# A change to a kernel

A Trainium2 kernel in raw Bass. Each change is traced through the code before it is run; then its result is given, and at the end why.

## The inputs

From the reference program:

~~~python
kernel_name = 'mk_conv_preact_d2_conv_nchw256_r2_3f93f1'
~~~

The reference program's inputs, by name, type and shape:

~~~text
x: float32 [2, 128, 32, 32]
L0_conv_Wq: float32 [8, 16, 16]
L0_conv_bq: float32 [8, 16]
L0_conv_Wk: float32 [8, 16, 16]
L0_conv_bk: float32 [8, 16]
L0_conv_Wv: float32 [8, 16, 16]
L0_conv_bv: float32 [8, 16]
L0_conv_Wp: float32 [8, 16, 16]
L0_conv_bp: float32 [8, 16]
L1_conv_conv_w: float32 [128, 1, 7, 7]
L1_conv_conv_b: float32 [128]
L1_conv_ln_g: float32 [128]
L1_conv_ln_b: float32 [128]
L1_conv_w1: float32 [128, 512]
L1_conv_b1: float32 [512]
L1_conv_w2: float32 [512, 128]
L1_conv_b2: float32 [128]
~~~

## The kernel

This version passes the check below. Parts that the changes do not touch are left out, as marked.

~~~python
from contextlib import ExitStack
import concourse.bass as bass
from concourse import mybir
F32 = mybir.dt.float32
BF16 = mybir.dt.bfloat16
F32R = mybir.dt.float32r
ACT = mybir.ActivationFunctionType
ALU = mybir.AluOpType
AX = mybir.AxisListType
P = 128
B = 2
HEADS, D = 8, 16
SIDE = 32
N = SIDE * SIDE
T = B * HEADS
NT = N // P
HALF = N // 2
PARTS = 2
TERMS = 3
STACK = TERMS * D
ROWS = STACK + PARTS
# ... lines 22 to 25 left out
SCALE = float(D) ** -0.5
VW = 32
PR = 4
KS = 7
PAD = KS // 2
WIDE = SIDE + 2 * PAD
PADDED = WIDE * WIDE
SHIFTS = 4
CG = P // SHIFTS
GROUPS = P // CG
SPAN = 2
# ... lines 37 to 44 stand in the diff
PIECES = ((0, 0, N), (1, 0, HALF), (1, HALF, N))
OUTPUTS = PIECES[:-1] + ((1, HALF, HALF + N // 4), (1, HALF + N // 4, N))
SPLIT = tuple(max(SIDE // 2, SIDE // 2 + n - 1 - PAD) for n in PE_ROWS)
TOP = tuple(n + PAD for n in SPLIT)
GN_EPS = 1e-5
LN_EPS = 1e-6
(C_GROUP, C_WQ, C_WK) = range(0, 3 * P, P)
(V_BQ, V_BK, V_BP, V_CB, V_G, V_B, V_B2, V_B1) = range(3 * P, 3 * P + 8)
C_SOON = V_B1 + FC
# ... lines 54 to 68 stand in the diff
        t, j = divmod(n, NT)
        uses += [("half", n, c) for c in range(2)]
        if j == TURN_AT:
            uses.append(("turn", t))
# ... lines 73 to 75 left out
def rows_of(t):
    return t // 2 % 2 * GROUP_ROWS
def cell_of(t):
    return (t // 4 * 2 + t % 2) % CELLS * N
# ... lines 80 to 86 stand in the diff
    with ExitStack() as ctx:
        def sb(name, shape, dt=F32):
            return ctx.enter_context(nc.sbuf_tensor(name, shape, dt))
        def sem(name):
            return ctx.enter_context(nc.semaphore(name))
        xs = sb("xs", [P, B, N])
# ... lines 93 to 95 left out
        bout = sb("bout", [P, 1])
# ... lines 97 to 101 left out
        diag = sb("diag", [P, N])
        va = sb("va", [P, T * NT * VW])
        pr = sb("pr", [P, PR, N])
        mx = sb("mx", [P, 2, NT])
        mparts = sb("mparts", [P, 2, PARTS * NT], F32R)
# ... lines 107 to 114 stand in the diff
        xr = sb("xr", [P, GROUPS, PADDED + SHIFTS])
        wt = sb("wt", [P, TAPS, CG])
        gn_tiles = [[sb(f"gn{k}_{n}", [P, m]) for n, m in (("stats", 12), ("chan", 2), ("dev", 1), ("spread", 1),
                                                           ("vareps", 1), ("rstd", 1), ("mean", 1))]
# ... lines 119 to 122 left out
        zeros = sb("zeros", [P, NT])
# ... lines 124 to 130 left out
        ps = ctx.enter_context(nc.psum_tensor("ps", [P, 8, HALF], F32))
# ... lines 132 to 135 left out
        def bank(*use):
            return ps[:, bank_of[use], :]
        def mt_of(s):
# ... lines 139 to 151 stand in the diff
        yn = yc2
        hid = [halves[0].rearrange("p (f n) -> p f n", f=FC), pr]
        fin = [oc[:, b, :] for b in range(B)]
        lower = ps[:, 4:6, :].rearrange("p a n -> p (a n)")
        upper = ps[:, 6:8, :].rearrange("p a n -> p (a n)")
        projected = [sm, [upper, lower]]
        conv_out = sm[0]
        centred = sm[1]
        mlp_out = lower
# ... lines 161 to 171 left out
        ident = w[:, C_ID:C_ID + P]
        centre = w[:, C_CENTRE:C_CENTRE + P]
        group = w[:, C_GROUP:C_GROUP + P]
        ones = w[:, C_ONES:C_ONES + P]
        def vec(c, n=1):
            return w[:, c:c + n]
        def image(tile):
            return tile.rearrange("p (a c) -> p a c", c=SIDE)
        def window(k, tap):
            _, lo, hi = PIECES[k]
            dy, dx = tap // KS, tap % KS
            return xpad[:, 0:PADDED].rearrange("p (a c) -> p a c", c=WIDE)[
                :, lo // SIDE + dy:hi // SIDE + dy, dx:dx + SIDE]
        def weight(tap):
            return w[:, C_CONV + tap:C_CONV + tap + 1]
        made = {}
        def S(name, b=None):
            full = name if b is None else f"{name}_{b}"
            if full not in made:
                made[full] = sem(full)
            return made[full]
# ... lines 193 to 203 left out
        ot_ready = sem("ot_ready")
        rd_ready = sem("rd_ready")
        ot_done = sem("ot_done")
        block = ctx.enter_context(nc.Block())
        def gn_out(n, k):
            where = bank(("mean", "var")[k]) if n == B else mi
            return where[:, GN_AT + 2 * n + k:GN_AT + 2 * n + k + 1]
        def gn_half(v, n, c, source, *arrived):
# ... lines 212 to 217 stand in the diff
        def gn_spread(v, n):
            _, chan, dev, spread, _, _, mean = gn_tiles[n]
            v.wait_ge(S("gn_mean"), n + 1)
            v.wait_ge(S("gn_chan"), n + 1)
            nc.vector.tensor_copy(mean[:, :], gn_out(n, 0)).then_inc(S("gn_mean2"), 1)
            v.wait_ge(S("gn_mean2"), n + 1)
            nc.vector.tensor_tensor(dev[:, :], chan[:, 0:1], mean[:, :], ALU.subtract).then_inc(S("gn_dev"), 1)
            v.wait_ge(S("gn_dev"), n + 1)
            nc.vector.scalar_tensor_tensor(out=spread[:, :], in0=dev[:, :], scalar=dev[:, 0:1], in1=chan[:, 1:2],
                                           op0=ALU.mult, op1=ALU.add).then_inc(S("gn_spread"), 1)
        def gn_vareps(v, n):
            v.wait_ge(S("gn_var"), n + 1)
            nc.vector.tensor_scalar(gn_tiles[n][4][:, :], gn_out(n, 1), GN_EPS, None, ALU.add)\
                .then_inc(S("gn_ve"), 1)
        def gn_apply(v, n, source, dest, done):
            rs, mean = gn_tiles[n][5:7]
            v.wait_ge(S("gn_rstd"), n + 1)
            nc.vector.tensor_scalar(dest, source, mean[:, 0:1], rs[:, 0:1],
                                    ALU.subtract, ALU.mult).then_inc(done, 1)
# ... lines 237 to 240 left out
        def gn_pe_var(t, n):
            t.wait_ge(S("gn_spread"), n + 1)
            nc.tensor.matmul(gn_out(n, 1), group, gn_tiles[n][3][:, :], start=True, stop=True)\
                .then_inc(S("gn_var"), 1)
        def gn_pool(g, n):
            ve, rs = gn_tiles[n][4:6]
            g.wait_ge(S("gn_ve"), n + 1)
            nc.gpsimd.tensor_tensor(rs[:, :], ve[:, :], power[:, 0:1], ALU.pow).then_inc(S("gn_rstd"), 1)
        def stack(queue, i, t, n):
            order, dst = ((Q_ORDER, qs), (K_ORDER, ks))[i]
            queue.wait_ge(S(f"part{i}{n}", t // HEADS), 2 - t // HEADS)
            h = t % HEADS
            for g in range(TERMS):
                if order[g] == n:
# ... lines 255 to 260 stand in the diff
                cols = slice(c * HALF, (c + 1) * HALF)
                sp.dma_start(xs[:, 0, cols], x[0][:, cols]).then_inc(S(f"x_half{c}"), 16)
            sp.dma_start(w[:, 0:C_SOON], wpack[:, 0:C_SOON]).then_inc(S("w_soon"), 16)
            sp.dma_start(xs[:, 1, :], x[1]).then_inc(S("x_1"), 16)
            sp.dma_start(w[:, C_SOON:C_END], wpack[:, C_SOON:C_END]).then_inc(S("w"), 16)
            sp.dma_start(bv[:, :], bvrow.rearrange("a p -> p a")).then_inc(S("bv"), 16)
            for n in range(PARTS):
                stack(sp, 0, 0, n)
            sp.wait_ge(S("part11", 0), 2)
            for n in range(PARTS):
                stack(sp, 0, 1, n)
            sp.wait_ge(S("minus"), 1)
# ... lines 273 to 281 left out
            sp.dma_start(w1s[:, :], w1).then_inc(S("w12"), 16)
            sp.dma_start(w2s[:, :, :], w2.rearrange("(f p) c -> p f c", p=P)).then_inc(S("w12"), 16)
            def row_max(s):
                sp.wait_ge(mt_done, s + 1)
# ... lines 286 to 288 left out
            def next_stack(t):
                if t not in (2, 3, 4, 6):
                    sp.wait_ge(st_ready, 2 * NT * (last_in_cell(t) + 1))
                for n in range(PARTS):
                    stack(sp, 0, t, n)
                    stack(sp, 1, t, n)
            def ends(b, h):
                return ((0, TOP[b] * WIDE), (TOP[b] * WIDE, (SIDE + PE_ROWS[b] - 1) * WIDE))[h]
# ... lines 297 to 330 stand in the diff
            sp.wait_ge(S("out"), 16 * len(OUTPUTS))
        @block.gpsimd
        def _(g):
            nc.gpsimd.memset(power[:, :], -0.5).then_inc(S("power"), 1)
            nc.gpsimd.memset(zeros[:, :], 0.0).then_inc(S("power"), 1)
# ... lines 336 to 338 left out
            nc.gpsimd.memset(va[:, :].rearrange("p (t v) -> p t v", v=VW)[:, :, D:D + 1], 1.0).then_inc(S("va0"), 1)
# ... lines 340 to 344 left out
            def split_max(s):
                r = s % 2
                if s >= 2:
                    g.wait_ge(mt_ready, s - 1)
                g.wait_ge(max_done, NT * s + NT)
                high, low = (mparts[:, r, n * NT:(n + 1) * NT] for n in range(PARTS))
                nc.gpsimd.tensor_copy(high, mx[:, r, :]).then_inc(m_step, 1)
                g.wait_ge(m_step, 2 * s + 1)
                nc.gpsimd.tensor_tensor(low, mx[:, r, :], high, ALU.subtract).then_inc(m_step, 1)
# ... lines 354 to 362 left out
            nc.gpsimd.memset(xpad[:, :], 0.0).then_inc(S("xpad0"), 1)
            nc.gpsimd.tensor_tensor(
                wt[:, :, :], w[:, C_TAPS:C_CONV].rearrange("p (m a) -> p m a", a=1).broadcast_to([P, TAPS, CG]),
                w[:, C_MASK:C_MASK + CG].rearrange("p (a c) -> p a c", a=1).broadcast_to([P, TAPS, CG]),
# ... lines 367 to 372 stand in the diff
                    if k == 0:
                        g.wait_ge(S("xpad", 0), 2)
                        nc.gpsimd.tensor_scalar(image(acc_pool), window(0, tap), weight(tap), 0.0, ALU.mult, ALU.add)\
                            .then_inc(S("pool_tap"), 1)
                    else:
                        g.wait_ge(S("pool_tap"), k)
                        nc.gpsimd.tensor_scalar(image(product), window(0, tap), weight(tap), 0.0, ALU.mult, ALU.add)\
                            .then_inc(S("pool_product"), 1)
                        g.wait_ge(S("pool_product"), k)
                        nc.gpsimd.tensor_tensor(acc_pool, acc_pool, product, ALU.add).then_inc(S("pool_tap"), 1)
            def ln_pow(k):
# ... lines 384 to 400 stand in the diff
            ln_pow(2)
        @block.scalar
        def _(a):
            a.wait_ge(S("power"), 2)
            nc.scalar.activation(loaded[:, :], zeros[:, 0:1], ACT.Exp).then_inc(S("loaded"), 1)
            a.wait_ge(S("w_soon"), 16)
            a.wait_ge(S("va0"), 2)
            def values(b):
                a.wait_ge(S("projv", b), 1)
                for c in range(2):
                    for j in range(4):
                        last = nc.scalar.activation(
# ... lines 413 to 415 left out
                last.then_inc(S("va", b), 1)
# ... lines 417 to 421 left out
            for i in range(2):
                for c in range(2):
                    a.wait_ge(S(f"proj{i}", 0), c + 1)
                    cols = slice(c * HALF, (c + 1) * HALF)
# ... lines 426 to 431 left out
            for i in range(2):
                a.wait_ge(S(f"proj{i}", 1), 2)
# ... lines 434 to 436 left out
                    .then_inc(S(f"copied{i}"), 1)
            copy_max(0)
            values(1)
# ... lines 440 to 446 stand in the diff
                    n = NT * t + j
                    for c in range(2):
                        a.wait_ge(st_ready, 2 * n + c + 1)
                        if c == 0 and n >= PR:
                            a.wait_ge(pv_done, n - PR + 1)
                        nc.scalar.activation(pr[:, n % PR, c * HALF:(c + 1) * HALF], bank("half", n, c), ACT.Exp,
                                             scale=SCALE).then_inc(exp_done, 1)
                    if j == 0 and t:
                        copy_u(t - 1)
                    if j == TURN_AT and t + 1 < T:
                        copy_max(t + 1)
                        if t:
                            copy_turned(t - 1)
                    if j in also:
                        also[j]()
            def copy_turned(t):
# ... lines 463 to 471 stand in the diff
                nc.scalar.activation(sq[b][:, lo:hi], centred[:, lo:hi], ACT.Square).then_inc(S("sq"), 1)
# ... lines 473 to 480 stand in the diff
                b, lo, hi = PIECES[k]
                for f in range(first, end):
                    a.wait_ge(S("hid"), FC * k + f + 1)
                    a.wait_ge(S("b1"), 1)
# ... lines 485 to 494 stand in the diff
            ln_square(2)
            ln_centred(2)
            gelus(1, 2)
            gelus(2)
        @block.vector
        def _(v):
            def low_part(i, c):
                v.wait_ge(S(f"part{i}0", 0), c + 1)
                cols = slice(c * HALF, (c + 1) * HALF)
# ... lines 504 to 524 left out
            nc.vector.tensor_tensor(bout[:, :], mi[:, GN_AT + 4 * B:GN_AT + 4 * B + 1], vec(V_BP), ALU.add)\
                .then_inc(S("bout"), 1)
# ... lines 527 to 531 left out
            def normalise(t):
                r = t % 2
                if t < T - 2:
# ... lines 535 to 546 stand in the diff
                    if j == TURN_AT and t:
                        normalise(t - 1)
                    if j in also:
                        also[j]()
            def residual(c):
                v.wait_ge(S("projp", 0), c + 1)
# ... lines 553 to 559 stand in the diff
                sums = image(acc[b][:, first:end])
                for n in range(lo, DVE_TAPS[b] if hi is None else min(hi, DVE_TAPS[b])):
                    tap = PE_TAPS[b] + n
                    if n == 0:
# ... lines 564 to 586 stand in the diff
            def ln_eps(k):
                v.wait_ge(S("ln_turned"), k + 1)
                nc.vector.tensor_scalar(vareps[:, k, 0:tiles(k)], var_turned(k), LN_EPS, None, ALU.add)\
                    .then_inc(S("ln_ve"), 1)
            def ln_diag(k):
                v.wait_ge(S("ln_rstd"), k + 1)
                if k:
                    v.wait_ge(S("scale"), k)
                nc.vector.tensor_tensor(
# ... lines 596 to 598 left out
                    .then_inc(S("diag"), 1)
            def ln_apply(k):
                b, lo, hi = PIECES[k]
                v.wait_ge(S("scale"), k + 1)
                v.wait_ge(S("yc"), k + 1)
                nc.vector.tensor_tensor(yn[:, b, lo:hi], yc[b][:, lo:hi], scale_out(k)[:, 0:hi - lo], ALU.mult)\
                    .then_inc(S("yn"), 1)
# ... lines 606 to 664 stand in the diff
            ln_copy(2)
            ln_eps(2)
            ln_diag(2)
# ... lines 668 to 671 left out
        def _(t_):
            def project(b, i, lo=0, hi=2):
                t_.wait_ge(S("xn", b), 1)
                if b:
                    t_.wait_ge(*((S("va", 0), 1) if i else (S("bout"), 1)))
                for c in range(lo, hi):
                    last = nc.tensor.matmul(projected[b][i][:, c * HALF:(c + 1) * HALF], vec(C_WQ + i * P, P),
                                            xn[:, b, c * HALF:(c + 1) * HALF], start=True, stop=True)
                    last.then_inc(S(f"proj{i}", b), 1)
# ... lines 681 to 695 left out
            def keep_busy(n):
                for _ in range(n):
                    nc.tensor.matmul(pv, warm[:, 0:P], warm[:, :], start=True, stop=True)
# ... lines 699 to 710 left out
            def scores(k, c):
# ... lines 712 to 718 left out
                last = nc.tensor.matmul(sm[k % 2][:, c * HALF:(c + 1) * HALF],
# ... lines 720 to 722 left out
                if c == 1:
                    last.then_inc(s_ready, 1)
            def free(*use):
# ... lines 726 to 731 left out
                elif kind == "turn":
                    t_.wait_ge(mt_done, min(of[0] + 2, T))
                    if T - 1 > of[0] > 0:
# ... lines 735 to 742 stand in the diff
                    t_.wait_ge(S("gn_mean2"), B + 1)
                elif kind == "var":
                    t_.wait_ge(S("gn_ve"), B + 1)
# ... lines 746 to 756 stand in the diff
                if j == 0 and c == 0:
                    t_.wait_ge(s_mrow[t % 2], 16 * (t // 2 + 1))
                rows = slice(rows_of(t), rows_of(t) + ROWS)
                nc.tensor.matmul(bank("half", n, c), ks[rows, cell_of(t) + j * P:cell_of(t) + (j + 1) * P],
                                 qs[rows, cell_of(t) + c * HALF:cell_of(t) + (c + 1) * HALF],
                                 start=True, stop=True).then_inc(st_ready, 1)
            def times_v(n):
# ... lines 764 to 767 left out
                for q in range(4):
                    last = nc.tensor.matmul(out_v[q * VW:(q + 1) * VW, :], va[:, n * VW:(n + 1) * VW],
                                            pr[:, n % PR, 2 * P * q:2 * P * (q + 1)],
                                            start=(j == 0), stop=(j == NT - 1))
                last.then_inc(pv_done, 1)
# ... lines 773 to 777 left out
            def head(t, also=()):
                for j in range(NT):
                    n = NT * t + j
                    both_scores(n)
# ... lines 782 to 788 stand in the diff
                        finish(*FINISH[t, j])
                    if j % 2 == 0 and n:
                        times_v(n - 2)
                        times_v(n - 1)
                    for at, function, *arguments in also:
                        if at == j:
# ... lines 795 to 807 stand in the diff
                    gn_pe_mean(t_, B)
                elif kind == "var":
                    gn_pe_var(t_, B)
# ... lines 811 to 833 left out
            t_.wait_ge(S("kones"), 32)
            t_.wait_ge(S("va", 1), 1)
            for t in range(T - 2):
# ... lines 837 to 843 stand in the diff
                for m in range(lo, hi):
                    dy, e = m // SPAN, m % SPAN
                    at = (dy + half * SIDE // 2) * WIDE + e * SHIFTS
                    for g in range(GROUPS):
                        rows = xr[:, g, at:at + SIDE // 2 * WIDE].rearrange("p (a c) -> p a c", c=WIDE)
                        last = nc.tensor.matmul(conv_out[g * CG:(g + 1) * CG, half * HALF:(half + 1) * HALF],
                                                wt[:, g * KS * SPAN + m, :], rows[:, :, 0:SIDE],
                                                start=(m == 0), stop=(m == PE_RUNS[b] - 1))
                if hi == PE_RUNS[b]:
                    last.then_inc(S(f"conv{half}", b), 1)
            def first_bias():
                t_.wait_ge(S("w12"), 32)
                t_.wait_ge(max_done, NT * T)
                for f in range(FC):
                    last = nc.tensor.matmul(sm[1][:, f:f + 1], w1s[:, f * P:(f + 1) * P], vec(V_B), start=True, stop=True)
                last.then_inc(S("lnb"), 1)
# ... lines 860 to 886 left out
            def ln_scale(k):
                t_.wait_ge(S("diag"), k + 1)
                t_.wait_ge(*((S("yn"), 2) if k == 2 else (S("yc"), k + 1)))
                for c in range(len(banks(k))):
                    last = nc.tensor.matmul(scale_out(k)[:, c * HALF:(c + 1) * HALF], ones,
                                            diag[:, c * HALF:(c + 1) * HALF], start=True, stop=True)
                last.then_inc(S("scale"), 1)
            def mlp(k, f, c=None):
                b = PIECES[k][0]
                if f == 0:
                    t_.wait_ge(S("yn"), k + 1)
                    t_.wait_ge(S("w1g"), 1)
                elif f >= 2:
                    t_.wait_ge(S("gelu"), FC * k + f - 1)
                for n, cols in enumerate(banks(k)):
                    if c is None or c == n:
                        last = nc.tensor.matmul(sm[f % 2][:, cols], w1g[:, f * P:(f + 1) * P],
                                                yn[:, b, cols], start=True, stop=True)
                if c != 0:
                    last.then_inc(S("hid"), 1)
            def mlp_down(k, f):
                b = PIECES[k][0]
                t_.wait_ge(S("gelu"), FC * k + f + 1)
                if f == 0:
# ... lines 911 to 917 stand in the diff
                if f == FC - 1:
                    last.then_inc(S("mlp"), 1)
# ... lines 920 to 950 stand in the diff
            centre_out(1)
            conv(1, 1, 2, 4)
            ln_var(1)
# ... lines 954 to 977 left out
def kernel(**inputs):
# ... lines 979 to 981 left out
    def get(name):
        return np.ascontiguousarray(inputs[name])
# ... lines 984 to 989 left out
    eye = np.eye(P, dtype=f32)
# ... lines 991 to 993 left out
    conv_w = get("L1_conv_conv_w").reshape(P, KS, KS)
    taps = np.zeros((SHIFTS, CG, GROUPS, KS, SPAN), conv_w.dtype)
    for s in range(SHIFTS):
# ... lines 997 to 1009 stand in the diff
        "bvrow": get("L0_conv_bv").reshape(1, P),
        "ones3": np.ones((PARTS, T * N), mybir.dt.np(BF16)),
        "w1": get("L1_conv_w1"),
# ... lines 1013 to 1021 left out
~~~

## The check

Each version is built for the chip and then run in the instruction-level simulator with its race detector on. The run must end, and the outputs must be finite and agree with the reference within bounds. A version can fail by a data race, a semaphore race, a deadlock, NaN or inf, wrong values, a read of memory that it has not written, or a refusal by the build. The simulator fills memory that was never written with NaN and refuses most reads of bytes that still belong to an earlier tile.

## Change 1, to the kernel above

~~~diff
--- before.py
+++ after.py
@@ -37,8 +37,8 @@
 TAPS = GROUPS * KS * SPAN
 HID = 4 * P
 FC = HID // P
-PE_RUNS = (7, 10)
-DVE_TAPS = (14, 14)
+PE_RUNS = (7, 9)
+DVE_TAPS = (12, 17)
 PE_TAPS = tuple(n // SPAN * KS + n % SPAN * SHIFTS for n in PE_RUNS)
 PE_ROWS = tuple(-(-n // SPAN) for n in PE_RUNS)
 POOL_TAPS = KS * KS - PE_TAPS[0] - DVE_TAPS[0]
@@ -54,15 +54,17 @@
 (C_WV, C_WP, C_ID, C_CENTRE, C_MEAN, C_ONES, C_MASK) = range(C_SOON, C_SOON + 7 * P, P)
 C_TAPS = C_MASK + CG
 C_CONV = C_TAPS + TAPS
-C_END = C_CONV + KS * KS
+C_DEN = C_CONV + KS * KS
+C_LAST = C_DEN + P
+C_END = C_LAST + P
 AHEAD = 2 * NT - 3
 LATER = 2
 UT_AT = 128
 GN_AT = 384
 TURN_AT = 4
 BANKS = (4, 5, 7)
-FINISH = {(HEADS, 6): ("oc", 0), (HEADS + 1, 0): ("oc", 1), (HEADS + 1, 6): ("proj", 0), (HEADS + 2, 0): ("proj", 1),
-          (HEADS + 2, 6): ("mean",), (HEADS + 3, 0): ("var",)}
+LAST = (HEADS - 1) * D
+FINISH = {(HEADS + 1, 0): ("proj", 0), (HEADS + 1, 2): ("proj", 1), (T - 2, 5): ("mean",), (T - 1, 0): ("var",)}
 def uses_of_banks():
     uses = []
     for n in range(T * NT):
@@ -80,7 +82,7 @@
 def last_in_cell(t):
     return max(s for s in range(t) if rows_of(s) == rows_of(t) and cell_of(s) == cell_of(t))
 def build(nc, x, wpack, bvrow, ones3, w1, w2, out):
-    pad_dram = nc.dram_tensor("pad_dram", (B, P, PADDED + SHIFTS), F32, kind="Internal").ap()
+    pad_dram = nc.dram_tensor("pad_dram", (P, PADDED + SHIFTS), F32, kind="Internal").ap()
     uses = uses_of_banks()
     bank_of = {use: BANKS[n % len(BANKS)] for n, use in enumerate(uses)}
     previous = {use: uses[n - len(BANKS)] for n, use in enumerate(uses) if n >= len(BANKS)}
@@ -107,8 +109,11 @@
         mrows = sb("mrows", [PARTS * NT, 2, P], F32R)
         u = sb("u", [P, 2, 2 * P])
         us = sb("us", [P, 2, 2 * P])
-        rden = sb("rden", [P, 2, 4, 2])
-        ot = sb("ot", [P, NT, T * D])
+        rden = sb("rden", [P, 2, 2 * P])
+        on = sb("on", [P, 2, 2 * P])
+        rowsums = sb("rowsums", [P, SIDE, KS])
+        inside = sb("inside", [P, N])
+        nshift = sb("nshift", [P, B])
         oc = sb("oc", [P, B, N])
         x1 = xs
         xpad = sb("xpad", [P, PADDED + SHIFTS])
@@ -139,13 +144,13 @@
             return (bank("turn", s - 1) if s else mi)[0:PARTS * NT, 0:P]
         def ut_of(t):
             return (bank("turn", t + 1) if t + 1 < T else mi)[:, UT_AT:UT_AT + 2 * P]
-        def otp_of(t):
-            return (us[:, t % 2, :] if t < T - 2 else ut_of(t)).rearrange("p (k q v) -> p q k v", q=4, v=VW)
+        def den_of(t):
+            return us[:, t % 2, :] if t < T - 2 else ut_of(t)
         halves = [hl[:, b, :, :, :].rearrange("p i r n -> p (i r n)").bitcast(F32) for b in range(B)]
         spare = halves[1]
         acc = [spare[:, b * N:(b + 1) * N] for b in range(B)]
-        acc_pool = spare[:, 2 * N:3 * N]
-        product = spare[:, 3 * N:4 * N]
+        acc_pool = halves[0][:, 0:N]
+        product = halves[0][:, N:2 * N]
         y = [xn[:, b, :] for b in range(B)]
         yc = [yc2[:, b, :] for b in range(B)]
         sq = y
@@ -212,6 +217,11 @@
             v.wait_ge(*arrived)
             nc.vector.bn_stats(gn_tiles[n][0][:, 6 * c:6 * c + 6],
                                source[:, c * HALF:(c + 1) * HALF]).then_inc(S("gn_stats"), 1)
+        def gn_shift(v, n):
+            rs, mean = gn_tiles[n][5:7]
+            v.wait_ge(S("gn_rstd"), n + 1)
+            nc.vector.tensor_scalar(nshift[:, n - B:n - B + 1], mean[:, 0:1], rs[:, 0:1], -1.0, ALU.mult, ALU.mult)\
+                .then_inc(S("gn_shift"), 1)
         def gn_aggregate(v, n):
             v.wait_ge(S("gn_stats"), 2 * n + 2)
             nc.vector.bn_aggr(gn_tiles[n][1][:, :], gn_tiles[n][0][:, :]).then_inc(S("gn_chan"), 1)
@@ -255,6 +265,9 @@
                     queue.dma_start(
                         dst[rows_of(t) + g * D:rows_of(t) + (g + 1) * D, cell_of(t):cell_of(t) + N].bitcast(F32),
                         hl[h * D:(h + 1) * D, t // HEADS, i, n, :].bitcast(F32)).then_inc(S("stack", t), 16)
+        inner = xpad[:, 0:PADDED].rearrange("p (a c) -> p a c", c=WIDE)[:, PAD:PAD + SIDE, PAD:PAD + SIDE]
+        def x1_rows(b, lo, hi):
+            return (image(x1[:, 0, :]) if b == 0 else inner)[:, lo // SIDE:hi // SIDE, :]
         @block.sync
         def _(sp):
             for c in range(2):
@@ -297,34 +310,48 @@
             def send_pad(b, h):
                 lo, hi = ends(b, h)
                 sp.wait_ge(S("xpad", b), h + 1)
-                sp.dma_start(pad_dram[b, :, lo + h * (SHIFTS - 1):hi + SHIFTS - 1],
+                sp.dma_start(pad_dram[:, lo + h * (SHIFTS - 1):hi + SHIFTS - 1],
                              xpad[:, lo + h * (SHIFTS - 1):hi + SHIFTS - 1]).then_inc(S(f"pad_sent{h}", b), 16)
             def fill(b, h):
                 lo, hi = ends(b, h)
                 sp.wait_ge(S(f"pad_sent{h}", b), 16)
-                if b and not h:
+                for s in range(SHIFTS):
+                    sp.dma_start(xr[s * CG:(s + 1) * CG, :, lo:hi],
+                                 pad_dram[:, lo + s:hi + s].rearrange("(g c) n -> c g n", c=CG))\
+                        .then_inc(S(f"rep{h}", b), 16)
+            def fill_directly(b, h):
+                lo, hi = ends(b, h)
+                sp.wait_ge(S("xpad", b), h + 1)
+                if h == 0:
                     sp.wait_ge(S("conv0", b - 1), 1)
                     sp.wait_ge(S("conv1", b - 1), 1)
                 for s in range(SHIFTS):
-                    sp.dma_start(xr[s * CG:(s + 1) * CG, :, lo:hi],
-                                 pad_dram[b, :, lo + s:hi + s].rearrange("(g c) n -> c g n", c=CG))\
-                        .then_inc(S(f"rep{h}", b), 16)
+                    for g in range(GROUPS):
+                        sp.dma_start(xr[s * CG:(s + 1) * CG, g, lo:hi], xpad[g * CG:(g + 1) * CG, lo + s:hi + s])\
+                            .then_inc(S(f"rep{h}", b), 16)
+            def collect(t):
+                b, h = divmod(t, HEADS)
+                sp.wait_ge(ot_done, t + 1)
+                for q in range(4):
+                    sp.dma_start(oc[h * D:(h + 1) * D, b, 2 * P * q:2 * P * (q + 1)], on[q * VW:q * VW + D, t % 2, :])\
+                        .then_inc(S("collected", t % 2), 16)
             row_max(0)
             for t in range(1, T):
                 row_max(t)
+                if t >= 2:
+                    collect(t - 2)
                 if t + 3 < T:
                     next_stack(t + 3)
-                if t == T - 4:
+                if t == T - 5:
                     send_pad(0, 0)
                     send_pad(0, 1)
+                elif t == T - 4:
+                    fill(0, 0)
                 elif t == T - 3:
-                    fill(0, 0)
-                elif t == T - 2:
                     fill(0, 1)
+            collect(T - 2)
             for h in range(2):
-                send_pad(1, h)
-            for h in range(2):
-                fill(1, h)
+                fill_directly(1, h)
             for k, (b, lo, hi) in enumerate(OUTPUTS):
                 sp.wait_ge(S("fin"), k + 1)
                 sp.dma_start(out[b][:, lo:hi], fin[b][:, lo:hi]).then_inc(S("out"), 16)
@@ -367,6 +394,29 @@
                 ALU.mult).then_inc(S("wt"), 1)
             g.wait_ge(S("w12"), 32)
             nc.gpsimd.tensor_scalar(w1g[:, :], w1s[:, :], vec(V_G), 0.0, ALU.mult, ALU.add).then_inc(S("w1g"), 1)
+            def add_in(n, to, what):
+                if n:
+                    g.wait_ge(S("inside"), n)
+                else:
+                    g.wait_ge(S("inside0"), 2)
+                nc.gpsimd.tensor_tensor(to, to, what, ALU.add).then_inc(S("inside"), 1)
+            def valid(d):
+                return max(0, PAD - d), min(SIDE, SIDE + PAD - d)
+            def taps_inside():
+                nc.gpsimd.memset(rowsums[:, :, :], 0.0).then_inc(S("inside0"), 1)
+                nc.gpsimd.memset(inside[:, :], 0.0).then_inc(S("inside0"), 1)
+                for d in range(KS):
+                    lo, hi = valid(d)
+                    add_in(d, rowsums[:, lo:hi, :],
+                           w[:, C_CONV + d * KS:C_CONV + (d + 1) * KS].rearrange("p (a d) -> p a d", a=1)
+                           .broadcast_to([P, hi - lo, KS]))
+                for d in range(KS):
+                    lo, hi = valid(d)
+                    add_in(KS + d, image(inside)[:, :, lo:hi], rowsums[:, :, d:d + 1].broadcast_to([P, SIDE, hi - lo]))
+            def pad_image():
+                g.wait_ge(S("xpad0"), 1)
+                g.wait_ge(S("x1", 0), 2)
+                nc.gpsimd.tensor_copy(inner, image(x1[:, 0, :])).then_inc(S("xpad", 0), 2)
             def conv_taps(lo, hi):
                 for k in range(lo, hi):
                     tap = PE_TAPS[0] + DVE_TAPS[0] + k
@@ -384,17 +434,22 @@
                 g.wait_ge(S("ln_ve"), k + 1)
                 nc.gpsimd.tensor_tensor(rstd[:, k, 0:tiles(k)], vareps[:, k, 0:tiles(k)], power[:, 0:tiles(k)],
                                         ALU.pow).then_inc(S("ln_rstd"), 1)
-            for s in range(2, T - 3):
+            split_max(2)
+            taps_inside()
+            for s in range(3, HEADS + 4):
                 split_max(s)
+            pad_image()
+            g.wait_ge(S("stack", HEADS - 1), 16 * 2 * TERMS)
+            conv_taps(0, 2)
+            split_max(T - 4)
+            conv_taps(2, 5)
+            split_max(T - 3)
+            conv_taps(5, 8)
+            split_max(T - 2)
+            conv_taps(8, 11)
+            split_max(T - 1)
+            conv_taps(11, POOL_TAPS)
             gn_pool(g, B)
-            g.wait_ge(S("stack", T - 1), 16 * 2 * TERMS)
-            conv_taps(0, 1)
-            split_max(T - 3)
-            conv_taps(1, 3)
-            split_max(T - 2)
-            conv_taps(3, 5)
-            split_max(T - 1)
-            conv_taps(5, POOL_TAPS)
             ln_pow(0)
             gn_pool(g, B + 1)
             ln_pow(1)
@@ -440,7 +495,7 @@
             def copy_u(t):
                 a.wait_ge(pv_done, NT * t + NT)
                 if t >= 2:
-                    a.wait_ge(ot_ready, t - 1)
+                    a.wait_ge(ot_done, t - 1)
                 nc.scalar.activation(u[:, t % 2, :], out_v, ACT.Copy).then_inc(u_ready, 1)
             def head(t, also={}):
                 for j in range(NT):
@@ -463,9 +518,6 @@
                 if t >= 2:
                     a.wait_ge(ot_done, t - 1)
                 nc.scalar.activation(us[:, t % 2, :], ut_of(t), ACT.Copy).then_inc(us_ready, 1)
-            def copy_oc(c):
-                a.wait_ge(S("ot_T", 0), c + 1)
-                nc.scalar.activation(oc[:, 0, c * HALF:(c + 1) * HALF], bank("oc", c), ACT.Copy).then_inc(S("oc", 0), 1)
             def ln_square(k):
                 b, lo, hi = PIECES[k]
                 a.wait_ge(S("centred"), k + 1)
@@ -473,8 +525,7 @@
             def ln_centred(k):
                 b, lo, hi = PIECES[k]
                 nc.scalar.activation(yc[b][:, lo:hi], centred[:, lo:hi], ACT.Copy).then_inc(S("yc"), 1)
-            also = {HEADS: {6: lambda: copy_oc(0)}, HEADS + 1: {0: lambda: copy_oc(1)},
-                    T - 1: {2: lambda: ln_square(0), 3: lambda: ln_centred(0)}}
+            also = {T - 1: {4: lambda: ln_square(0), 5: lambda: ln_centred(0)}}
             for t in range(T):
                 head(t, also.get(t, {}))
             def gelus(k, first=0, end=FC):
@@ -485,10 +536,7 @@
                     nc.scalar.activation(hid[b][:, f, lo:hi], sm[f % 2][:, lo:hi], ACT.Gelu,
                                          bias=b1s[:, f:f + 1]).then_inc(S("gelu"), 1)
             copy_u(T - 1)
-            gelus(0, 0, 1)
-            a.wait_ge(S("ot_T", 1), 1)
-            nc.scalar.activation(oc[:, 1, 0:HALF], lower[:, 0:HALF], ACT.Copy).then_inc(S("oc", 1), 1)
-            gelus(0, 1)
+            gelus(0)
             ln_square(1)
             ln_centred(1)
             gelus(1, 0, 2)
@@ -535,12 +583,11 @@
                     v.wait_ge(us_ready, t + 1)
                 else:
                     v.wait_ge(ot_ready, t + 1)
-                nc.vector.reciprocal(rden[:, r, :, :], otp_of(t)[:, :, :, D]).then_inc(rd_ready, 1)
+                if t >= 2:
+                    v.wait_ge(S("collected", r), 64 * (t // 2))
+                nc.vector.reciprocal(rden[:, r, :], den_of(t)).then_inc(rd_ready, 1)
                 v.wait_ge(rd_ready, t + 1)
-                nc.vector.tensor_tensor(
-                    ot[:, :, t * D:(t + 1) * D].rearrange("p (q k) d -> p q k d", k=2),
-                    otp_of(t)[:, :, :, 0:D],
-                    rden[:, r, :, :].rearrange("p q (k a) -> p q k a", a=1).broadcast_to([P, 4, 2, D]), ALU.mult).then_inc(ot_done, 1)
+                nc.vector.tensor_tensor(on[:, r, :], u[:, r, :], rden[:, r, :], ALU.mult).then_inc(ot_done, 1)
             def head(t, also={}):
                 for j in range(NT):
                     maxima(*divmod(NT * t + j + AHEAD, NT))
@@ -553,7 +600,6 @@
                 cols = slice(c * HALF, (c + 1) * HALF)
                 nc.vector.scalar_tensor_tensor(out=x1[:, 0, cols], in0=bank("proj", c), scalar=bout[:, 0:1], in1=xs[:, 0, cols],
                                                op0=ALU.add, op1=ALU.add).then_inc(S("x1", 0), 1)
-            inner = xpad[:, 0:PADDED].rearrange("p (a c) -> p a c", c=WIDE)[:, PAD:PAD + SIDE, PAD:PAD + SIDE]
             def conv_taps(k, lo, hi=None):
                 b, first, end = PIECES[k]
                 before = DVE_TAPS[b] * (k - b)
@@ -564,23 +610,35 @@
                         v.wait_ge(S("xpad", b), 2)
                         if b == 0:
                             v.wait_ge(S("stack", T - 1), 16 * 2 * TERMS)
-                        nc.vector.tensor_scalar(sums, window(k, tap), weight(tap), vec(V_CB), ALU.mult, ALU.add)\
+                        nc.vector.tensor_scalar(sums, window(k, tap), weight(tap), 0.0, ALU.mult, ALU.add)\
                             .then_inc(S("dve_tap", b), 1)
                     else:
                         v.wait_ge(S("dve_tap", b), before + n)
                         nc.vector.scalar_tensor_tensor(out=sums, in0=window(k, tap), scalar=weight(tap), in1=sums,
                                                        op0=ALU.mult, op1=ALU.add).then_inc(S("dve_tap", b), 1)
+            def border(b):
+                v.wait_ge(S("gn_shift"), b + 1)
+                v.wait_ge(S("inside"), 2 * KS)
+                if b:
+                    v.wait_ge(S("scale"), 1)
+                nc.vector.tensor_scalar(diag[:, :], inside[:, :], nshift[:, b:b + 1], vec(V_CB), ALU.mult, ALU.add)\
+                    .then_inc(S("border"), 1)
             def conv_sum(k):
                 b, lo, hi = PIECES[k]
+                rs = gn_tiles[B + b][5][:, 0:1]
                 v.wait_ge(S("dve_tap", b), DVE_TAPS[b] * (k - b + 1))
                 if b == 0:
                     v.wait_ge(S("pool_tap"), POOL_TAPS)
                     nc.vector.tensor_tensor(acc[0], acc[0], acc_pool, ALU.add).then_inc(S("acc"), 1)
                     v.wait_ge(S("acc"), 1)
+                v.wait_ge(S("border"), b + 1)
+                nc.vector.scalar_tensor_tensor(out=acc[b][:, lo:hi], in0=acc[b][:, lo:hi], scalar=rs, in1=diag[:, lo:hi],
+                                               op0=ALU.mult, op1=ALU.add).then_inc(S("scaled"), 1)
+                v.wait_ge(S("scaled"), k + 1)
                 v.wait_ge(S(f"conv{lo // HALF}", b), 1)
                 v.wait_ge(S(f"conv{hi // HALF - 1}", b), 1)
-                nc.vector.tensor_tensor(y[b][:, lo:hi], conv_out[:, lo:hi], acc[b][:, lo:hi], ALU.add)\
-                    .then_inc(S("y"), 1)
+                nc.vector.scalar_tensor_tensor(out=y[b][:, lo:hi], in0=conv_out[:, lo:hi], scalar=rs, in1=acc[b][:, lo:hi],
+                                               op0=ALU.mult, op1=ALU.add).then_inc(S("y"), 1)
             def ln_copy(k):
                 v.wait_ge(S("ln_var"), k + 1)
                 nc.vector.tensor_copy(variance[:, k, 0:quarter(k)], var_out(k)).then_inc(S("ln_row"), 1)
@@ -606,59 +664,72 @@
             def output(k):
                 for b, lo, hi in OUTPUTS[k:] if k == len(PIECES) - 1 else OUTPUTS[k:k + 1]:
                     v.wait_ge(S("mlp"), k + 1)
-                    nc.vector.scalar_tensor_tensor(out=fin[b][:, lo:hi], in0=mlp_out[:, lo:hi], scalar=vec(V_B2),
-                                                   in1=x1[:, b, lo:hi], op0=ALU.add, op1=ALU.add).then_inc(S("fin"), 1)
-            def apply_mid(b, c):
-                rows = slice(c * SPLIT[b], SPLIT[b] if c == 0 else SIDE)
-                v.wait_ge(S("xpad0"), 1)
-                gn_apply(v, B + b, image(x1[:, b, :])[:, rows, :], inner[:, rows, :], S("xpad", b))
+                    nc.vector.scalar_tensor_tensor(out=image(fin[b][:, lo:hi]), in0=image(mlp_out[:, lo:hi]),
+                                                   scalar=vec(V_B2), in1=x1_rows(b, lo, hi),
+                                                   op0=ALU.add, op1=ALU.add).then_inc(S("fin"), 1)
+            def residual_padded(c):
+                lo, hi = (0, SPLIT[1] * SIDE) if c == 0 else (SPLIT[1] * SIDE, N)
+                if c == 0:
+                    v.wait_ge(S("pool_tap"), POOL_TAPS)
+                    v.wait_ge(S("dve_tap", 0), DVE_TAPS[0])
+                    for h in range(2):
+                        v.wait_ge(S(f"pad_sent{h}", 0), 16)
+                    v.wait_ge(S("projp", 1), 4)
+                nc.vector.scalar_tensor_tensor(out=inner[:, lo // SIDE:hi // SIDE, :], in0=image(lower[:, lo:hi]),
+                                               scalar=bout[:, 0:1], in1=image(xs[:, 1, lo:hi]),
+                                               op0=ALU.add, op1=ALU.add).then_inc(S("xpad", 1), 1)
             for k in range(AHEAD):
                 maxima(*divmod(k, NT))
-            also = {HEADS + 1: {6: lambda: residual(0), 7: lambda: gn_half(v, B, 0, x1[:, 0, :], S("x1", 0), 1)},
-                    HEADS + 2: {0: lambda: residual(1),
-                                2: lambda: gn_half(v, B, 1, x1[:, 0, :], S("x1", 0), 2),
-                                3: lambda: gn_aggregate(v, B),
-                                6: lambda: gn_spread(v, B)},
-                    HEADS + 3: {0: lambda: gn_vareps(v, B), 2: lambda: apply_mid(0, 0), 3: lambda: apply_mid(0, 1)}}
+            also = {HEADS + 1: {1: lambda: residual(0), 3: lambda: residual(1)}}
             for t in range(T - 2):
                 head(t, also.get(t, {}))
             for k in range(NT * (T - 2) + AHEAD, NT * T):
                 maxima(*divmod(k, NT))
-            conv_taps(0, 0, 4)
+            for c in range(2):
+                gn_half(v, B, c, x1[:, 0, :], S("x1", 0), 2)
+            gn_aggregate(v, B)
+            conv_taps(0, 0, 2)
             normalise(T - 3)
-            conv_taps(0, 4)
+            conv_taps(0, 2, 5)
+            gn_spread(v, B)
+            conv_taps(0, 5, 7)
             v.wait_ge(S("lnb"), 1)
             nc.vector.tensor_tensor(b1s[:, :], sm[1][:, 0:FC], vec(V_B1, FC), ALU.add).then_inc(S("b1"), 1)
+            conv_taps(0, 7, 10)
+            gn_vareps(v, B)
+            conv_taps(0, 10)
+            gn_shift(v, B)
+            border(0)
             conv_sum(0)
             normalise(T - 2)
             ln_copy(0)
             ln_eps(0)
             ln_diag(0)
+            normalise(T - 1)
             ln_apply(0)
-            normalise(T - 1)
-            v.wait_ge(S("ot_T", 1), 2)
-            nc.vector.tensor_copy(oc[:, 1, HALF:N], lower[:, HALF:N]).then_inc(S("oc_low"), 1)
             for c in range(2):
-                v.wait_ge(S("projp", 1), c + 1)
-                cols = slice(c * HALF, (c + 1) * HALF)
-                nc.vector.scalar_tensor_tensor(out=x1[:, 1, cols], in0=lower[:, cols], scalar=bout[:, 0:1],
-                                               in1=xs[:, 1, cols], op0=ALU.add, op1=ALU.add).then_inc(S("x1", 1), 1)
+                residual_padded(c)
             for c in range(2):
-                gn_half(v, B + 1, c, x1[:, 1, :], S("x1", 1), c + 1)
+                v.wait_ge(S("xpad", 1), 2)
+                nc.vector.bn_stats(gn_tiles[B + 1][0][:, 6 * c:6 * c + 6],
+                                   inner[:, c * SIDE // 2:(c + 1) * SIDE // 2, :]).then_inc(S("gn_stats"), 1)
             gn_aggregate(v, B + 1)
+            conv_taps(1, 0, 4)
             gn_spread(v, B + 1)
+            conv_taps(1, 4, 8)
             gn_vareps(v, B + 1)
-            for h in range(2):
-                v.wait_ge(S(f"pad_sent{h}", 0), 16)
-            for c in range(2):
-                apply_mid(1, c)
-            conv_taps(1, 0)
+            conv_taps(1, 8)
+            gn_shift(v, B + 1)
+            border(1)
             conv_taps(2, 0, 4)
             output(0)
-            conv_taps(2, 4)
+            conv_taps(2, 4, 9)
             conv_sum(1)
+            conv_taps(2, 9, 11)
             ln_copy(1)
+            conv_taps(2, 11, 13)
             ln_eps(1)
+            conv_taps(2, 13)
             ln_diag(1)
             ln_apply(1)
             conv_sum(2)
@@ -735,8 +806,6 @@
                         t_.wait_ge(us_ready, of[0])
                     elif of[0]:
                         t_.wait_ge(ot_done, of[0])
-                elif kind == "oc":
-                    t_.wait_ge(S("oc", 0), of[0] + 1)
                 elif kind == "proj":
                     t_.wait_ge(S("x1", 0), of[0] + 1)
                 elif kind == "mean":
@@ -746,11 +815,9 @@
             def turn_max(s):
                 t_.wait_ge(m_step, 2 * s + 2)
                 nc.tensor.transpose(mt_of(s), mparts[:, s % 2, :].bitcast(F32), ident).then_inc(mt_ready, 1)
-            def turn_u(t):
+            def denominators(t):
                 t_.wait_ge(u_ready, t + 1)
-                for i in range(2):
-                    last = nc.tensor.transpose(ut_of(t)[:, i * P:(i + 1) * P], u[:, t % 2, i * P:(i + 1) * P], ident)
-                last.then_inc(ot_ready, 1)
+                nc.tensor.matmul(ut_of(t), vec(C_DEN, P), u[:, t % 2, :], start=True, stop=True).then_inc(ot_ready, 1)
             def scores_t(n, c):
                 t, j = divmod(n, NT)
                 free("half", n, c)
@@ -782,7 +849,7 @@
                     if j == TURN_AT:
                         free("turn", t)
                         if t:
-                            turn_u(t - 1)
+                            denominators(t - 1)
                         if t + 1 < T:
                             turn_max(t + 1)
                     if (t, j) in FINISH:
@@ -795,13 +862,9 @@
                             function(*arguments)
             def finish(kind, *of):
                 free(kind, *of)
-                if kind == "oc":
-                    t_.wait_ge(ot_done, HEADS)
-                    for i in range(NT // 2):
-                        last = nc.tensor.transpose(bank("oc", *of)[:, i * P:(i + 1) * P], ot[:, of[0] * NT // 2 + i, 0:P], ident)
-                    last.then_inc(S("ot_T", 0), 1)
-                elif kind == "proj":
-                    t_.wait_ge(S("oc", 0), of[0] + 1)
+                if kind == "proj":
+                    for r in range(2):
+                        t_.wait_ge(S("collected", r), 64 * HEADS // 2)
                     nc.tensor.matmul(bank("proj", *of), vec(C_WP, P), oc[:, 0, of[0] * HALF:(of[0] + 1) * HALF],
                                      start=True, stop=True).then_inc(S("projp", 0), 1)
                 elif kind == "mean":
@@ -837,7 +900,7 @@
                 head(t)
             def conv(b, half, lo, hi):
                 if lo == 0:
-                    t_.wait_ge(S(f"rep{half}", b), 16 * SHIFTS)
+                    t_.wait_ge(S(f"rep{half}", b), 16 * SHIFTS * (GROUPS if b else 1))
                     if b == 0:
                         t_.wait_ge(S("wt"), 1)
                         t_.wait_ge(max_done, NT * T - 1)
@@ -911,7 +974,7 @@
                     if k:
                         t_.wait_ge(S("fin"), 1)
                     else:
-                        t_.wait_ge(S("x1", 1), 2)
+                        t_.wait_ge(S("xpad", 1), 2)
                 for cols in banks(k):
                     last = nc.tensor.matmul(mlp_out[:, cols], w2s[:, f, :], hid[b][:, f, cols],
                                             start=(f == 0), stop=(f == FC - 1), skip_group_check=True)
@@ -920,31 +983,33 @@
             units = PE_RUNS[0]
             quads = [(conv, 0, n // units, n % units, n % units + 1) for n in range(2 * units)]
             head(T - 2, [(5, first_bias)] + [(3 + n // 3, *quads[n]) for n in range(2 * units)])
-            head(T - 1, [(1, centre_out, 0), (3, ln_var, 0), (5, ln_turn, 0), (7, ln_scale, 0)])
+            head(T - 1, [(3, centre_out, 0), (6, ln_var, 0), (7, ln_turn, 0)])
             times_v(NT * T - 2)
             times_v(NT * T - 1)
-            mlp(0, 0, 0)
-            turn_u(T - 1)
-            mlp(0, 0, 1)
+            for r in range(2):
+                t_.wait_ge(S("collected", r), 64 * (HEADS - r))
+            for c in range(2):
+                nc.tensor.matmul(lower[:, c * HALF:(c + 1) * HALF], w[0:LAST, C_WP:C_WP + P],
+                                 oc[0:LAST, 1, c * HALF:(c + 1) * HALF], start=True, stop=False, skip_group_check=True)
+            denominators(T - 1)
+            ln_scale(0)
             t_.wait_ge(ot_done, T)
-            for i in range(NT):
-                last = nc.tensor.transpose(lower[:, i * P:(i + 1) * P], ot[:, i, P:2 * P], ident)
-                if i % (NT // 2) == NT // 2 - 1:
-                    last.then_inc(S("ot_T", 1), 1)
-            mlp(0, 1, 0)
-            for c, done in enumerate((S("oc", 1), S("oc_low"))):
-                t_.wait_ge(done, 1)
-                nc.tensor.matmul(lower[:, c * HALF:(c + 1) * HALF], vec(C_WP, P), oc[:, 1, c * HALF:(c + 1) * HALF],
-                                 start=True, stop=True).then_inc(S("projp", 1), 1)
-            mlp(0, 1, 1)
+            for n, q in enumerate((0, 2, 1, 3)):
+                if n == 2:
+                    t_.wait_ge(S("projp", 1), 2)
+                nc.tensor.matmul(lower[:, 2 * P * q:2 * P * (q + 1)], w[q * VW:(q + 1) * VW, C_LAST:C_LAST + P],
+                                        on[q * VW:(q + 1) * VW, (T - 1) % 2, :], start=False, stop=True,
+                                        skip_group_check=True).then_inc(S("projp", 1), 1)
+            mlp(0, 0)
+            mlp(0, 1)
             mlp(0, 2)
             gn_pe_mean(t_, B + 1)
             mlp(0, 3, 0)
+            mlp(0, 3, 1)
+            mlp_down(0, 0)
             gn_pe_var(t_, B + 1)
-            mlp(0, 3, 1)
-            for f in range(FC):
+            for f in range(1, FC):
                 mlp_down(0, f)
-            keep_busy(16)
             units = PE_RUNS[1]
             conv(1, 0, 0, units)
             conv(1, 1, 0, 2)
@@ -997,13 +1062,17 @@
         for e in range(SPAN):
             if e * SHIFTS + s < KS:
                 taps[s, :, :, :, e] = conv_w[:, :, e * SHIFTS + s].reshape(GROUPS, CG, KS).transpose(1, 0, 2)
+    den = np.kron(np.eye(4, dtype=f32), np.outer(np.arange(VW) == D, np.ones(VW)).astype(f32))
+    last = np.zeros((4, VW, P), get("L0_conv_Wp").dtype)
     columns = [get(n).reshape(P, 1) for n in ("L0_conv_bq", "L0_conv_bk", "L0_conv_bp", "L1_conv_conv_b",
                                               "L1_conv_ln_g", "L1_conv_ln_b", "L1_conv_b2")]
     wq, wk, wv, wp = (heads_on_diagonal(get(f"L0_conv_W{n}")) for n in "qkvp")
+    last[:, 0:D, :] = wp[(HEADS - 1) * D:HEADS * D, :]
+    last = last.reshape(P, P)
     wpack = np.concatenate(
         [in_group, wq, wk] + columns + [get("L1_conv_b1").reshape(FC, P).T]
         + [wv, wp, eye, centre, np.full((P, P), 1.0 / P, f32), np.ones((P, P), f32), mask,
-           taps.reshape(P, TAPS), conv_w.reshape(P, KS * KS)], axis=1)
+           taps.reshape(P, TAPS), conv_w.reshape(P, KS * KS), den, last], axis=1)
     arrays = {
         "x": get("x").reshape(B, P, N),
         "wpack": np.ascontiguousarray(wpack),
~~~

### Trace

1. The diff in order.
- Constants: `PE_RUNS` (7, 9), `DVE_TAPS` (12, 17), columns `C_DEN`/`C_LAST`, a shorter `FINISH`.
- Tiles: `ot` goes; `on`, `rowsums`, `inside`, `nshift` and a larger `rden` come; `acc_pool`/`product` move to `halves[0]`.
- Helpers: `den_of`, `gn_shift`, `inner`, `x1_rows`.
- sync: one-image `pad_dram`, `fill_directly`, `collect`.
- gpsimd: `taps_inside`, `pad_image`, reordered taps.
- scalar: `copy_oc` goes, `copy_u` waits on `ot_done`.
- vector: `normalise`, `border`, `conv_sum`, `residual_padded`, a new tail.
- tensor: `denominators`, a projection split between `oc` and `on`, `mlp_down(0, 0)` earlier.
- Host: `den`, `last`.

2. Tap counts. `PE_TAPS` is 7//2\*7+4 = 25 and 9//2\*7+0 = 28 by the formula `n // SPAN * KS + n % SPAN * SHIFTS`: for 9, n//2 = 4 gives 28, and n%2 = 1 adds 4, so 32 (the "+0" was a slip). Image 1: 32+17 = 49. Image 0: 25+12 = 37, so `POOL_TAPS` = 12 and `conv_taps(11, POOL_TAPS)` is one tap. All 49 are covered.

3. Does the direct fill cover what the PE reads? `PE_ROWS` = (4, 5), `SPLIT` = (16, 17), `TOP` = (19, 20). For image 1 the first half fills 0..760; m = 8 has dy = 4 and reads rows 4..19, ending by 760. Second half: (4+16)\*38+608 = 1368, equal to the end. Shift s = 3 reads to 763, row 20 columns 0..2, which are border zeros and outside `inner`, so half 1's write does not meet it. 16 DMAs times 16 is 256, as `GROUPS if b else 1` says. The `conv0`/`conv1` waits protect `xr`.

4. New normalisation algebra. The convolution runs on raw x1; the result should be rs\*conv(x1) − mean\*rs\*inside + bias. `nshift` is mean\*rs\*−1, and `border` makes `inside*nshift + V_CB`; `conv_sum` applies rs to both `acc` and `conv_out`. `valid(0)` = (3, 32), `valid(3)` = (0, 32), `valid(6)` = (0, 29): right for rows and columns. `inside` receives 7+7 = 14 increments, matching `2 * KS`; each `add_in` waits for its predecessor, the first for both memsets.

5. Is `diag` overwritten while `conv_sum(2)` needs it? `border(1)` writes all N columns after `S("scale")` ≥ 1. `ln_diag(1)` precedes `conv_sum(2)`, which reads HALF..N. The destination line of `ln_diag` is left out; `ln_scale(1)` reads one bank, `diag[:, 0:HALF]`, and the piece is HALF wide, which points to the lower half only. Between `conv_sum(0)` and `ln_diag(0)` the wait on `scaled` closes it.

6. `acc_pool` in `halves[0]`. Pool waits for stack 7 only; are stacks 0..6 finished? `split_max(11)` precedes, whose `max_done` depends on scores that read the stacked heads. Batch 1 heads use `halves[1]`. Later `hid[0]` row 0 overlaps `acc_pool`, but `gelus(0)` depends on `yn`, hence on `conv_sum(0)`, which waited for `pool_tap` 12.

7. `collect` and `on`. Each t adds 4\*16 = 64 to `collected` of its parity. `normalise(2)` waits for 64, `normalise(15)` for 448 (t = 1..13). `collect(t+2)` needs `ot_done` of a `normalise` that waited for collect t, so two rounds never mix on the semaphore, and all waits are full sums. PE at (9, 0) wants 256 on both parities: t = 0..7. `collect(7)` is in trip 9, after `row_max(9)`, fed by `copy_max(9)` in scalar head 8 and `normalise(7)` in vector head 8. No cycle.

8. `denominators`. `den` has row 32q+16 all ones over its 32 columns, so each partition gets its block's sum. `u` is now read by `normalise`; `copy_u` waits `ot_done >= t - 1`, i.e. `normalise(t-2)`. `on` rows 16..31 meet zero rows of `last`; finiteness of the `va` columns past 16 rests on left-out lines.

9. `FINISH` banks. `proj` 0 at (9, 0) occupies a bank reused three uses later, at (9, 2, 0), after `x1` ≥ 1. Vector does `residual(0)` at j = 1 after maximum 86, scored by PE at j = 1. `proj` 1 at (9, 2) is reused at (9, 4), and `residual(1)` is at j = 3. `mean` at (14, 5) needs `gn_chan`, made before `normalise(13)`; `var` at (15, 0) needs `gn_spread`, which needs only head 14. These close.

10. The tail. PE head 15 waits at j = 3 for `y` (its wait is left out). Vector reaches `conv_sum(0)` after `gn_vareps` (PE at (15, 0)) and `gn_pool`, placed after the pool taps, so no loop. `normalise(14)` follows `denominators(14)` at j = 4. `ln_turn(0)` at j = 7 needs `ln_copy(0)`. Then PE waits for `collected` 512 and 448: t = 0..14 even and 1..13 odd, and `collect(T - 2)` has only `ot_done` 15 to meet. `normalise(15)` waits for `denominators(15)`, issued before `ln_scale(0)`.

11. The accumulating projection. K = 112 reads `oc` rows 0..111, all collected. It starts both banks over 128 partitions, so the bits are set; 32-row matmuls then add. The Trainium skill says different row tiles may not write one bank at once: q = 0 and 1 share bank 4, 2 and 3 bank 5, and `S("projp", 1)` ≥ 2 separates them. The first pair follows `ot_done` T, which implies that the K = 112 matmuls are complete, since matmuls complete in order. Partitions 0/32/64/96 are legal starts for these 32-row operands. The bank of `mi`, written by `denominators(15)` meanwhile and by `gn_pe_var` between `mlp_down(0, 0)` and `(0, 1)`, is left out.

12. `residual_padded` waits for pool taps, vector taps, both `pad_sent` and `projp` 4 before rewriting `xpad`; `mlp_down` waits `xpad` 2 before rewriting `lower`. `output` takes image 1's residual from `inner`, unnormalised.

13. Legality. `bn_stats` takes a 16×32 view, 512 elements. `pad_image` increments by 2 on a compute instruction; the Trainium skill's summary says compute semaphores go by 1, so this carries some doubt, though no printed check refuses 2. Each vector instruction has one PSUM tensor. Space grows by 2048−64+2048+896+4096+8+1024−8192 = 1864 bytes, small.

14. Weighing: no certain fault on the printed lines. The riskiest new access is the row-tiled accumulation into `lower`, closed by `t_.wait_ge(S("projp", 1), 2)`. Residual doubt lies with the builder's view of the increment of 2 and the 3-D `bn_stats`, and with the bank of `mi`. The forecast is a pass.

Verdict before the run: it passes the check (chance of passing: 72 in 100).

### Result

The version passed the check.

## Why change 1 passed

A near version failed with a data race:

~~~text
PsumBankConflict: PSUM bank conflict (core 0): PE WRITE(ps) and the earlier PE WRITE(ps) both use PSUM bank 4, partitions 0-31, and nothing orders them: the earlier instruction is PE instruction #1215 and engine PE is only synchronized with PE instructions through #1212. PSUM collision: two Tensor Engine matmuls from different row tiles (stationary operands at SBUF partitions 0 and 32, tiling mode 32x128) write the same PSUM bank quadrant (partitions 0-127 and 0-127) without ordering. The PE array runs different row tiles of one tiling mode concurrently; on trn2 this is NRT error 1004 (PSUM_COLLISION) at 4 or more fp32 columns per matmul and silently wrong sums at 1-2 columns.
[cut]
~~~

From that version to this one:

~~~diff
--- before.py
+++ after.py
@@ -675,5 +675,5 @@
                     for h in range(2):
                         v.wait_ge(S(f"pad_sent{h}", 0), 16)
-                    v.wait_ge(S("projp", 1), 1)
+                    v.wait_ge(S("projp", 1), 4)
                 nc.vector.scalar_tensor_tensor(out=inner[:, lo // SIDE:hi // SIDE, :], in0=image(lower[:, lo:hi]),
                                                scalar=bout[:, 0:1], in1=image(xs[:, 1, lo:hi]),
@@ -995,9 +995,10 @@
             ln_scale(0)
             t_.wait_ge(ot_done, T)
-            for q in range(4):
-                last = nc.tensor.matmul(lower[:, 2 * P * q:2 * P * (q + 1)], w[q * VW:(q + 1) * VW, C_LAST:C_LAST + P],
+            for n, q in enumerate((0, 2, 1, 3)):
+                if n == 2:
+                    t_.wait_ge(S("projp", 1), 2)
+                nc.tensor.matmul(lower[:, 2 * P * q:2 * P * (q + 1)], w[q * VW:(q + 1) * VW, C_LAST:C_LAST + P],
                                         on[q * VW:(q + 1) * VW, (T - 1) % 2, :], start=False, stop=True,
-                                        skip_group_check=True)
-            last.then_inc(S("projp", 1), 1)
+                                        skip_group_check=True).then_inc(S("projp", 1), 1)
             mlp(0, 0)
             mlp(0, 1)
~~~

The place most easily broken is the last head's accumulation into `lower`. The four `start=False` matmuls take their stationary operand from `w[q * VW:(q + 1) * VW, ...]`, so they sit in row tiles 0, 32, 64 and 96. Each writes 256 columns on all 128 partitions: q = 0 and 1 lie in bank 4, q = 2 and 3 in bank 5.

The rule comes from the PSUM page and from the message: different row tiles of one tiling mode may not write one bank quadrant unordered. Disjoint columns do not help.

The near version issued `for q in range(4)` with one increment after the last. Its message names bank 4 and stationary operands at partitions 0 and 32, so the pair is q = 0 and q = 1.

The passing version issues 0, 2, 1, 3, so neighbours use different banks, and `t_.wait_ge(S("projp", 1), 2)` holds q = 1 and 3 until q = 0 and 2 have completed. The first pair is kept behind the K = 112 matmuls by `t_.wait_ge(ot_done, T)`, reached through `denominators(T - 1)`.

With one increment per matmul, the reader in `residual_padded` must ask for 4. That threshold with a lower value under four increments is not run. The near version on a chip is also not run; the message gives error 1004 at this width.

The trace in hindsight. The forecast was right. Step 11 decided it: it paired q = 0 with 1 and 2 with 3 by bank, and named the row-tile rule and the wait that separates them.

Step 13 is false in "Each vector instruction has one PSUM tensor": the true limit met is at most one, and `nc.vector.tensor_tensor(acc[0], acc[0], acc_pool, ALU.add)` has none. The byte sum of 1864 and the counts 256, 512 and 448 recount correctly.

The pass settles for build and simulator the increment of 2 in `pad_image` and the three-dimensional `bn_stats` input.

Steps 5, 6, 8, 9 and 11 lean on left-out lines: the destination of `ln_diag`, the stack waits in the scores, the spare `va` columns, the order of bank uses and the bank of `mi`.

To carry over. When a projection is split into matmuls whose operands start at different 32-partition rows, list the PSUM bank of each output and require a completed semaphore wait or an explicit drain between two row tiles of one tiling mode that write one bank quadrant, even at disjoint columns. When increments are added per matmul, recount each reader's threshold.
